# First-turn gathers for two looked-up tables, and a re-banked MLP tail in the last turn of the DLRM tower kernel

A Trainium2 kernel in raw Bass, reviewed for correctness before it was run.

## The reference

~~~python
import numpy as np
import jax
import jax.numpy as jnp
def _softmax(x, axis=-1):
    return jax.nn.softmax(x, axis=axis)
def _gelu(x):
    return jax.nn.gelu(x, approximate=True)
def _silu(x):
    return jax.nn.silu(x)
def _sigmoid(x):
    return jax.nn.sigmoid(x)
def _layernorm(x, axis=-1, eps=1e-05):
    m = jnp.mean(x, axis=axis, keepdims=True)
    v = jnp.var(x, axis=axis, keepdims=True)
    return (x - m) / jnp.sqrt(v + eps)
def _scatter_add(tgt, idx, src, axis=0):
    return tgt.at[idx].add(src)
def _segment_sum(src, seg, n):
    return jax.ops.segment_sum(src, seg, n)
kernel_name = 'mk_dlrm_tower_d1_rec_r8_a98112'
def setup_inputs(seed: int=0):
    np.random.seed(seed)
    _w = jnp.asarray
    def _rec_inputs():
        import jax
        import jax.numpy as jnp
        _tk = jax.random.key(seed)
        ids = jnp.stack([jax.random.randint(jax.random.fold_in(_tk, 200 + f), (2048,), 0, v, jnp.int32) for f, v in enumerate([1000, 1000, 1000, 1000, 1250, 1250, 125000, 1000, 1000, 1000, 1250, 12500, 1000, 1000, 1250, 12500, 1250, 1000, 1250, 1000, 1250, 12500, 1250, 1000, 1000, 12500])], axis=1)
        tbl_0 = 0.05 * jax.random.normal(jax.random.fold_in(_tk, 500 + 0), (1000, 128), jnp.float32)
        tbl_1 = 0.05 * jax.random.normal(jax.random.fold_in(_tk, 500 + 1), (1000, 128), jnp.float32)
        tbl_2 = 0.05 * jax.random.normal(jax.random.fold_in(_tk, 500 + 2), (1000, 128), jnp.float32)
        tbl_3 = 0.05 * jax.random.normal(jax.random.fold_in(_tk, 500 + 3), (1000, 128), jnp.float32)
        tbl_4 = 0.05 * jax.random.normal(jax.random.fold_in(_tk, 500 + 4), (1250, 128), jnp.float32)
        tbl_5 = 0.05 * jax.random.normal(jax.random.fold_in(_tk, 500 + 5), (1250, 128), jnp.float32)
        tbl_6 = 0.05 * jax.random.normal(jax.random.fold_in(_tk, 500 + 6), (125000, 128), jnp.float32)
        tbl_7 = 0.05 * jax.random.normal(jax.random.fold_in(_tk, 500 + 7), (1000, 128), jnp.float32)
        tbl_8 = 0.05 * jax.random.normal(jax.random.fold_in(_tk, 500 + 8), (1000, 128), jnp.float32)
        tbl_9 = 0.05 * jax.random.normal(jax.random.fold_in(_tk, 500 + 9), (1000, 128), jnp.float32)
        tbl_10 = 0.05 * jax.random.normal(jax.random.fold_in(_tk, 500 + 10), (1250, 128), jnp.float32)
        tbl_11 = 0.05 * jax.random.normal(jax.random.fold_in(_tk, 500 + 11), (12500, 128), jnp.float32)
        tbl_12 = 0.05 * jax.random.normal(jax.random.fold_in(_tk, 500 + 12), (1000, 128), jnp.float32)
        tbl_13 = 0.05 * jax.random.normal(jax.random.fold_in(_tk, 500 + 13), (1000, 128), jnp.float32)
        tbl_14 = 0.05 * jax.random.normal(jax.random.fold_in(_tk, 500 + 14), (1250, 128), jnp.float32)
        tbl_15 = 0.05 * jax.random.normal(jax.random.fold_in(_tk, 500 + 15), (12500, 128), jnp.float32)
        tbl_16 = 0.05 * jax.random.normal(jax.random.fold_in(_tk, 500 + 16), (1250, 128), jnp.float32)
        tbl_17 = 0.05 * jax.random.normal(jax.random.fold_in(_tk, 500 + 17), (1000, 128), jnp.float32)
        tbl_18 = 0.05 * jax.random.normal(jax.random.fold_in(_tk, 500 + 18), (1250, 128), jnp.float32)
        tbl_19 = 0.05 * jax.random.normal(jax.random.fold_in(_tk, 500 + 19), (1000, 128), jnp.float32)
        tbl_20 = 0.05 * jax.random.normal(jax.random.fold_in(_tk, 500 + 20), (1250, 128), jnp.float32)
        tbl_21 = 0.05 * jax.random.normal(jax.random.fold_in(_tk, 500 + 21), (12500, 128), jnp.float32)
        tbl_22 = 0.05 * jax.random.normal(jax.random.fold_in(_tk, 500 + 22), (1250, 128), jnp.float32)
        tbl_23 = 0.05 * jax.random.normal(jax.random.fold_in(_tk, 500 + 23), (1000, 128), jnp.float32)
        tbl_24 = 0.05 * jax.random.normal(jax.random.fold_in(_tk, 500 + 24), (1000, 128), jnp.float32)
        tbl_25 = 0.05 * jax.random.normal(jax.random.fold_in(_tk, 500 + 25), (12500, 128), jnp.float32)
        _rk = jax.random.fold_in(_tk, 7)
        r_dense_features = -0.000520686 + 1.00062 * jax.random.normal(jax.random.fold_in(_rk, 101), (2048, 128), jnp.float32)
        W_top1 = 0.0405887 * jax.random.normal(jax.random.fold_in(_tk, 801), (607, 512), jnp.float32)
        W_top2 = 0.0441942 * jax.random.normal(jax.random.fold_in(_tk, 802), (512, 256), jnp.float32)
        W_top3 = 0.0625 * jax.random.normal(jax.random.fold_in(_tk, 803), (256, 1), jnp.float32)
        b_top1 = jnp.zeros((512,), jnp.float32)
        b_top2 = jnp.zeros((256,), jnp.float32)
        return (r_dense_features, ids, tbl_0, tbl_1, tbl_2, tbl_3, tbl_4, tbl_5, tbl_6, tbl_7, tbl_8, tbl_9, tbl_10, tbl_11, tbl_12, tbl_13, tbl_14, tbl_15, tbl_16, tbl_17, tbl_18, tbl_19, tbl_20, tbl_21, tbl_22, tbl_23, tbl_24, tbl_25, W_top1, b_top1, W_top2, b_top2, W_top3)
    r_dense_features, ids, tbl_0, tbl_1, tbl_2, tbl_3, tbl_4, tbl_5, tbl_6, tbl_7, tbl_8, tbl_9, tbl_10, tbl_11, tbl_12, tbl_13, tbl_14, tbl_15, tbl_16, tbl_17, tbl_18, tbl_19, tbl_20, tbl_21, tbl_22, tbl_23, tbl_24, tbl_25, W_top1, b_top1, W_top2, b_top2, W_top3 = _rec_inputs()
    def _L0_rec_setup():
        import jax, jax.numpy as jnp
        import numpy as np
        B, F, D = (2048, 26, 128)
        key = jax.random.key(seed)
        k1, k2 = jax.random.split(key)
        dense_features = jax.random.normal(k1, (B, D), dtype=jnp.float32)
        sparse_features = jax.random.normal(k2, (B, F, D), dtype=jnp.float32)
        return {'dense_features': dense_features, 'sparse_features': sparse_features}
    _L0_rec_all = _L0_rec_setup()
    _L0_rec_in = {k: v for k, v in _L0_rec_all.items() if k in ()}
    del _L0_rec_all
    return {'r_dense_features': r_dense_features, 'ids': ids, 'tbl_0': tbl_0, 'tbl_1': tbl_1, 'tbl_2': tbl_2, 'tbl_3': tbl_3, 'tbl_4': tbl_4, 'tbl_5': tbl_5, 'tbl_6': tbl_6, 'tbl_7': tbl_7, 'tbl_8': tbl_8, 'tbl_9': tbl_9, 'tbl_10': tbl_10, 'tbl_11': tbl_11, 'tbl_12': tbl_12, 'tbl_13': tbl_13, 'tbl_14': tbl_14, 'tbl_15': tbl_15, 'tbl_16': tbl_16, 'tbl_17': tbl_17, 'tbl_18': tbl_18, 'tbl_19': tbl_19, 'tbl_20': tbl_20, 'tbl_21': tbl_21, 'tbl_22': tbl_22, 'tbl_23': tbl_23, 'tbl_24': tbl_24, 'tbl_25': tbl_25, 'W_top1': W_top1, 'b_top1': b_top1, 'W_top2': W_top2, 'b_top2': b_top2, 'W_top3': W_top3}
def reference(r_dense_features, ids, tbl_0, tbl_1, tbl_2, tbl_3, tbl_4, tbl_5, tbl_6, tbl_7, tbl_8, tbl_9, tbl_10, tbl_11, tbl_12, tbl_13, tbl_14, tbl_15, tbl_16, tbl_17, tbl_18, tbl_19, tbl_20, tbl_21, tbl_22, tbl_23, tbl_24, tbl_25, W_top1, b_top1, W_top2, b_top2, W_top3):
    import jax
    import jax.numpy as jnp
    def _L0_rec_ref(dense_features, sparse_features):
        import jax, jax.numpy as jnp
        import numpy as np
        B, F, D = (2048, 26, 128)
        combined = jnp.concatenate([dense_features[:, None, :], sparse_features], axis=1)
        interactions = jnp.einsum('bfd,bgd->bfg', combined, combined)
        iu0, iu1 = np.triu_indices(F + 1, k=1)
        interactions_flat = interactions[:, iu0, iu1]
        return jnp.concatenate([dense_features, interactions_flat], axis=1)
    e = jnp.stack([tbl_0[ids[:, 0]], tbl_1[ids[:, 1]], tbl_2[ids[:, 2]], tbl_3[ids[:, 3]], tbl_4[ids[:, 4]], tbl_5[ids[:, 5]], tbl_6[ids[:, 6]], tbl_7[ids[:, 7]], tbl_8[ids[:, 8]], tbl_9[ids[:, 9]], tbl_10[ids[:, 10]], tbl_11[ids[:, 11]], tbl_12[ids[:, 12]], tbl_13[ids[:, 13]], tbl_14[ids[:, 14]], tbl_15[ids[:, 15]], tbl_16[ids[:, 16]], tbl_17[ids[:, 17]], tbl_18[ids[:, 18]], tbl_19[ids[:, 19]], tbl_20[ids[:, 20]], tbl_21[ids[:, 21]], tbl_22[ids[:, 22]], tbl_23[ids[:, 23]], tbl_24[ids[:, 24]], tbl_25[ids[:, 25]]], axis=1)
    z = _L0_rec_ref(r_dense_features, e)
    z = z.reshape(z.shape[0], -1)
    h = jnp.concatenate([z, r_dense_features], axis=1)
    h = jnp.maximum(h @ W_top1 + b_top1, 0.0)
    h = jnp.maximum(h @ W_top2 + b_top2, 0.0)
    y = h @ W_top3
    return y
_drawn_inputs = setup_inputs
def setup_inputs(seed=0):
    import zlib
    import numpy as np
    out = dict(_drawn_inputs(seed))
    spreads = {'b_top1': (0.0, 0.1), 'b_top2': (0.0, 0.1)}
    factors = {}
    for name, (base, spread) in spreads.items():
        noise = np.random.default_rng([zlib.crc32(name.encode()), seed]).standard_normal(out[name].shape)
        drawn = base * np.exp(spread * noise) if base else spread * noise
        out[name] = jnp.asarray(drawn.astype(out[name].dtype))
    for name, factor in factors.items():
        out[name] = (out[name] * factor).astype(out[name].dtype)
    return out
~~~

## The kernel before

This version passed the check below.

~~~python
import concourse.bass as bass
from concourse import mybir
from contextlib import ExitStack
P = 128
D = 128
BATCH = 2048
TILES = BATCH // P
TURNS = TILES // 2
SPAN = 2 * P
TABLES = 26
SLOTS = TABLES + 1
TWICE = 4
PLACES = SLOTS + TWICE
LOOKUP_TABLES = [0, 1, 2, 3, 7, 8, 9]
LOOKUPS = len(LOOKUP_TABLES)
LOOKUP_ROWS = 1000
BLOCK = 125
BLOCKS = LOOKUP_ROWS // BLOCK
COUPLES = -(-LOOKUPS // 2)
HOTS = 4
HOT_WAIT = [LOOKUPS - max(u for u in range(LOOKUPS) if u % HOTS == t) for t in range(HOTS)]
HOT_WAIT = [w + t for t, w in enumerate(HOT_WAIT)] + [HOTS] * (LOOKUPS - HOTS)
GATHER_TABLES = [t for t in range(TABLES) if t not in LOOKUP_TABLES]
GATHERS = len(GATHER_TABLES)
ROW_SLOTS = 1 + GATHERS
PACK = 4
PACKS = -(-ROW_SLOTS // PACK)
QUADS = 4
GROUPS = P // QUADS
HALF = GROUPS // 2
ROWS = P // QUADS
TOP = ROWS // 2
COLS = 5
TERMS = COLS + 1
WHOLE_MOVES = [(2, 0, 0, 1, 5, PLACES), (3, 0, 5, 1, 2, PLACES), (3, 2, 23, 1, 3, PLACES),
               (0, 0, 13, 1, 5, PLACES), (1, 0, 18, 1, 5, PLACES)]
TOP_MOVES = [(3, 0, 12, 14, 2, TOP), (2, 0, 7, 1, 5, TOP)]
LAST_MOVE = (3, 1, 5, 1, 2, 6)
def pair_places():
    place = {}
    for r, to, col, step, count, rows in WHOLE_MOVES + TOP_MOVES + [LAST_MOVE]:
        for n in range(count):
            for p in range(rows):
                place[ROWS * r + p, to + n] = (p % SLOTS, col + n * step)
    of_pair = {}
    for at, (f, g) in place.items():
        if f != g:
            of_pair[min(f, g), max(f, g)] = at
    assert len(of_pair) == SLOTS * (SLOTS - 1) // 2
    return of_pair
HIDDEN1, HIDDEN2 = 512, 256
CHUNKS1, CHUNKS2 = HIDDEN1 // P, HIDDEN2 // P
STEPS = CHUNKS1 + CHUNKS2 + 1
WIDTH = BLOCKS * D
W_PLACES = 5
ITEMS = LOOKUPS + TERMS
assert TWICE == PACK and LOOKUPS * WIDTH <= SPAN * PLACES
T_PACKS = [[2, 3], [2, 3, 4]]
BANK_ORDER = ([("lookup", t) for t in range(HOTS)] + [("pack", 0, k) for k in T_PACKS[0]]
              + [("lookup", t) for t in range(HOTS, LOOKUPS)] + [("pack", 1, k) for k in T_PACKS[1]])
assert len(BANK_ORDER) % 2 == 0 and COUPLES % 2 == 0
def build(nc, dense, ids, lookup_ids, gather_tables, lookup_tables, w_terms, b1, w2, b2, w3, out):
    fp32, f32r, i32 = mybir.dt.float32, mybir.dt.float32r, mybir.dt.int32
    ACT = mybir.ActivationFunctionType
    ALU = mybir.AluOpType
    with ExitStack() as ctx:
        def sbuf(name, shape, dtype=fp32):
            return ctx.enter_context(nc.sbuf_tensor(name, shape, dtype))
        def psum(name, shape):
            return ctx.enter_context(nc.psum_tensor(name, shape, fp32))
        def sem(name):
            return ctx.enter_context(nc.semaphore(name))
        idx = [sbuf(f"idx{b}", [P, TABLES], i32) for b in range(2)]
        rows = [sbuf(f"rows{b}", [P, ROW_SLOTS, D]) for b in range(2)]
        vecT = sbuf("vecT", [P, SPAN, PLACES])
        terms_high = sbuf("terms_high", [P, TERMS, SPAN], f32r)
        terms_low = sbuf("terms_low", [P, TERMS, SPAN], f32r)
        h2 = sbuf("h2", [P, CHUNKS2, SPAN])
        y = sbuf("y", [1, SPAN])
        w1_high = sbuf("w1_high", [P, TERMS, HIDDEN1], f32r)
        w1_low = sbuf("w1_low", [P, TERMS, HIDDEN1], f32r)
        w_dense = sbuf("w_dense", [P, HIDDEN1])
        w2s = sbuf("w2s", [P, CHUNKS1, HIDDEN2])
        w3s = sbuf("w3s", [P, CHUNKS2])
        b1s = sbuf("b1s", [P, CHUNKS1])
        b2s = sbuf("b2s", [P, CHUNKS2])
        ident = sbuf("ident", [P, P])
        table_high = [sbuf(f"table_high{t}", [BLOCK, BLOCKS, D], f32r) for t in range(LOOKUPS)]
        table_low = [sbuf(f"table_low{t}", [BLOCK, BLOCKS, D], f32r) for t in range(LOOKUPS)]
        onehot = [sbuf(f"onehot{n}", [BLOCK, BLOCKS, SPAN], f32r) for n in range(HOTS)]
        row_number = sbuf("row_number", [P, BLOCKS])
        lids = sbuf("lids", [LOOKUPS, SPAN], i32)
        lidf = sbuf("lidf", [LOOKUPS, SPAN], f32r)
        pick = sbuf("pick", [LOOKUPS, LOOKUPS, P], f32r)
        terms = sbuf("terms", [P, TERMS, P])
        h1 = sbuf("h1", [P, CHUNKS1, SPAN])
        w_room = sbuf("w_room", [P, CHUNKS1, SPAN])
        psT = [psum(f"psT{n}", [P, 512]) for n in range(2)]
        psI = [psum(f"psI{n}", [P, 512]) for n in range(2)]
        psG = [psum(f"psG{n}", [P, 512]) for n in range(2)]
        psM = [psum(f"psM{n}", [P, 512]) for n in range(2)]
        idx_in = [sem(f"idx_in{b}") for b in range(2)]
        dense_in = [sem(f"dense_in{b}") for b in range(2)]
        gathered = [sem(f"gathered{b}") for b in range(2)]
        gathering = sem("gathering")
        constants_in = sem("constants_in")
        lids_in = sem("lids_in")
        lids_taken = sem("lids_taken")
        item_in = [sem(f"item_in{n}") for n in range(ITEMS)]
        ident_zeroed = sem("ident_zeroed")
        ident_ready = sem("ident_ready")
        row_number_ready = sem("row_number_ready")
        pick_ready = sem("pick_ready")
        w_dense_ready = sem("w_dense_ready")
        item_high = sem("item_high")
        item_low = sem("item_low")
        terms_zeroed = sem("terms_zeroed")
        whole_moved = sem("whole_moved")
        tops_moved = sem("tops_moved")
        ids_spread = sem("ids_spread")
        onehot_ready = sem("onehot_ready")
        looked_up = sem("looked_up")
        lookup_moved = sem("lookup_moved")
        pack_ready = sem("pack_ready")
        packs_moved = [sem("even_packs_moved"), sem("odd_packs_moved")]
        gram_ready = sem("gram_ready")
        gram_moved = sem("gram_moved")
        terms_high_ready = sem("terms_high_ready")
        terms_low_ready = sem("terms_low_ready")
        mlp_ready = sem("mlp_ready")
        mlp_moved = sem("mlp_moved")
        y_stored = sem("y_stored")
        block = ctx.enter_context(nc.Block())
        def bank(*use):
            if use in BANK_ORDER:
                return psT[BANK_ORDER.index(use) % 2]
            return psG[use[2] % 2]
        def pack_slots(k):
            return min(PACK, ROW_SLOTS - k * PACK)
        def item(n):
            flat = "p j n -> p (j n)"
            if n < LOOKUPS:
                raw = vecT[0:BLOCK, :, :].rearrange("p s v -> p (s v)")[:, n * WIDTH:(n + 1) * WIDTH]
                return raw, table_high[n][:, :, :].rearrange(flat), table_low[n][:, :, :].rearrange(flat)
            w = n - LOOKUPS
            return w_dense[:, :] if w == COLS else w_place(w), w1_high[:, w, :], w1_low[:, w, :]
        def w_place(w):
            half = CHUNKS1 // 2
            place = [h1[:, 0:half, :], h1[:, half:CHUNKS1, :], h2[:, :, :], w_room[:, 0:half, :],
                     w_room[:, half:CHUNKS1, :]][w % W_PLACES]
            return place.rearrange("p j n -> p (j n)")
        @block.sync
        def _(sp):
            def load_idx(turn, b):
                sp.dma_start(idx[b][:, :], ids[bass.ds(turn * SPAN + b * P, P), :]).then_inc(idx_in[b], 16)
            def load_dense(turn, b):
                sp.dma_start(rows[b][:, 0, :], dense[bass.ds(turn * SPAN + b * P, P), :]).then_inc(dense_in[b], 16)
            def load_lids(turn):
                sp.dma_start(lids[:, :], lookup_ids[:, bass.ds(turn * SPAN, SPAN)]).then_inc(lids_in, 16)
            load_idx(0, 0)
            load_lids(0)
            load_idx(0, 1)
            load_dense(0, 0)
            load_dense(0, 1)
            for n in range(ITEMS):
                if n < LOOKUPS:
                    src = lookup_tables[n].rearrange("(k p) d -> p k d", p=BLOCK)
                    sp.dma_start(item(n)[0].rearrange("p (k d) -> p k d", k=BLOCKS), src).then_inc(item_in[n], 16)
                else:
                    w = n - LOOKUPS
                    if w == COLS:
                        sp.dma_start(w_dense[:, :], w_terms[:, w, :]).then_inc(item_in[n], 16)
                        w += 1
                    if w >= W_PLACES:
                        sp.wait_ge(item_low, LOOKUPS + w - W_PLACES + 1)
                    sp.dma_start(w_place(w), w_terms[:, w, :]).then_inc(item_in[n], 16)
                if n == LOOKUPS - 1:
                    sp.wait_ge(lids_taken, 1)
                    load_lids(1)
                    sp.wait_ge(gathered[0], 16 * GATHERS)
                    load_idx(1, 0)
            def loads(turn, more, first=False):
                for b in range(2):
                    if not (b == 0 and first):
                        sp.wait_ge(gathered[b], turn * (16 * GATHERS))
                        load_idx(turn, b)
                    sp.wait_ge(pack_ready, turn * (2 * PACKS) - (1 - b) * PACKS)
                    load_dense(turn, b)
                    if b == 0 and more:
                        sp.wait_ge(lids_taken, turn + 1)
                        load_lids(turn + 1)
            loads(1, True, True)
            with sp.Fori(2, TURNS - 1) as turn:
                loads(turn, True)
            loads(TURNS - 1, False)
        @block.gpsimd
        def _(pool):
            def gather(b):
                for s, t in enumerate(gather_tables):
                    f = GATHER_TABLES[s]
                    pool.indirect_dma_start(
                        out=rows[b][:, 1 + s, :], out_offset=None, in_=t,
                        in_offset=bass.IndirectOffsetOnAxis(ap=idx[b][:, f:f + 1], axis=0),
                    ).then_inc(gathered[b], 16)
            pool.memset(ident[:, :], 0.0).then_inc(ident_zeroed, 1)
            pool.iota(row_number[:, :], pattern=[[BLOCK, BLOCKS]], base=0, channel_multiplier=1,
                      allow_small_or_imprecise_dtypes=True).then_inc(row_number_ready, 1)
            pool.memset(terms[:, :, :], 0.0).then_inc(terms_zeroed, 1)
            pool.wait_ge(ident_zeroed, 1)
            pool.affine_select(out=ident[:, :], in_=ident[:, :], compare_op=ALU.not_equal, fill=1.0,
                               base=0, pattern=[[-1, P]], channel_multiplier=1).then_inc(ident_ready, 1)
            pool.wait_ge(idx_in[0], 16)
            gather(0)
            pool.wait_ge(idx_in[1], 16)
            gather(1)
            with pool.Fori(1, TURNS) as turn:
                for b in range(2):
                    pool.wait_ge(idx_in[b], turn * 16 + 16)
                    pool.wait_ge(pack_ready, turn * (2 * PACKS) - (1 - b) * PACKS)
                    pool.sem_inc(gathering, 1)
                    gather(b)
        @block.tensor
        def _(pe):
            def spread_ids(turn, q, first=False):
                if q >= 2:
                    pe.wait_ge(onehot_ready, turn * LOOKUPS + 2 * (q - 1))
                elif not first:
                    pe.wait_ge(onehot_ready, turn * LOOKUPS - (LOOKUPS - 2 * (COUPLES - 1) if q == 0 else 0))
                for n in range(min(2, LOOKUPS - 2 * q)):
                    last = pe.matmul(psI[q % 2][:, n * SPAN:(n + 1) * SPAN], pick[:, 2 * q + n, :],
                                     lidf[:, :], start=True, stop=True)
                last.then_inc(ids_spread, 1)
            def wait_packs(turn, b, n):
                odd = (n - 1) % 2
                each = PACKS // 2 if odd else (PACKS + 1) // 2
                pe.wait_ge(packs_moved[odd], turn * (2 * each) + b * each + (n + 1) // 2)
            def bank_empty(turn, *use, first=False):
                if use not in BANK_ORDER:
                    b, k = use[1:]
                    if k >= PACK:
                        wait_packs(turn, b, k - PACK + 1)
                    elif b == 1 or not first:
                        pe.wait_ge(gram_moved, turn * 4 + 2 * b - 1 + k % 2)
                    return
                at = BANK_ORDER.index(use) - 2
                if at >= 0:
                    before = BANK_ORDER[at]
                    if before[0] == "lookup":
                        pe.wait_ge(lookup_moved, turn * LOOKUPS + before[1] + 1)
                    else:
                        wait_packs(turn, before[1], before[2] + 1)
            def look_up(turn, t, first=False):
                bank_empty(turn, "lookup", t)
                if first:
                    pe.wait_ge(item_low, t + 1)
                pe.wait_ge(onehot_ready, turn * LOOKUPS + t + 1)
                o = bank("lookup", t)[:, 0:SPAN]
                for k in range(BLOCKS):
                    hot = onehot[t % HOTS][:, k, :]
                    pe.matmul(o, table_high[t][:, k, :], hot, start=k == 0, stop=False)
                    last = pe.matmul(o, table_low[t][:, k, :], hot, start=False, stop=k == BLOCKS - 1)
                last.then_inc(looked_up, 1)
            def transpose(turn, b, first=False):
                pe.wait_ge(gathered[b], turn * (16 * GATHERS) + 16 * GATHERS)
                pe.wait_ge(dense_in[b], turn * 16 + 16)
                for k in range(PACKS):
                    bank_empty(turn, "pack", b, k, first=first)
                    for s in range(pack_slots(k)):
                        last = pe.transpose(bank("pack", b, k)[:, s * P:(s + 1) * P],
                                            rows[b][:, k * PACK + s, :], ident[:, :])
                    last.then_inc(pack_ready, 1)
            def gram(turn, b, half):
                if half == 0:
                    wait_packs(turn, b, PACKS - 1)
                    wait_packs(turn, b, PACKS)
                    pe.wait_ge(lookup_moved, turn * LOOKUPS + LOOKUPS)
                for g in range(HALF):
                    for s in range(QUADS):
                        at = b * P + GROUPS * s + HALF * half + g
                        last = pe.matmul(
                            psG[half][ROWS * s:ROWS * s + PLACES, g * SLOTS:(g + 1) * SLOTS],
                            vecT[:, at, :], vecT[:, at, 0:SLOTS], start=True, stop=True)
                last.then_inc(gram_ready, 1)
            def layer1(m, c):
                if c == 0:
                    pe.wait_ge(terms_high_ready, m * 2 + 2)
                if c >= 2:
                    pe.wait_ge(mlp_moved, m * STEPS + c - 1)
                w = slice(c * P, (c + 1) * P)
                o = psM[c % 2][:, 0:SPAN]
                for j in range(TERMS):
                    pe.matmul(o, w1_high[:, j, w], terms_high[:, j, :], start=j == 0, stop=False)
                    pe.matmul(o, w1_low[:, j, w], terms_high[:, j, :], start=False, stop=False)
                if c == 0:
                    pe.wait_ge(terms_low_ready, m * 2 + 2)
                for j in range(TERMS):
                    last = pe.matmul(o, w1_high[:, j, w], terms_low[:, j, :], start=False, stop=j == TERMS - 1)
                last.then_inc(mlp_ready, 1)
            def layer2(m, c):
                pe.wait_ge(mlp_moved, m * STEPS + CHUNKS1)
                for k in range(CHUNKS1):
                    last = pe.matmul(psM[c % 2][:, 0:SPAN], w2s[:, k, c * P:(c + 1) * P], h1[:, k, :],
                                     start=k == 0, stop=k == CHUNKS1 - 1)
                last.then_inc(mlp_ready, 1)
            def layer3(m):
                pe.wait_ge(mlp_moved, m * STEPS + CHUNKS1 + CHUNKS2)
                for k in range(CHUNKS2):
                    last = pe.matmul(psM[0][0:1, 0:SPAN], w3s[:, k:k + 1], h2[:, k, :],
                                     start=k == 0, stop=k == CHUNKS2 - 1)
                last.then_inc(mlp_ready, 1)
            pe.wait_ge(pick_ready, 1)
            pe.wait_ge(lids_taken, 1)
            spread_ids(0, 0, True)
            spread_ids(0, 1, True)
            look_up(0, 0, True)
            look_up(0, 1, True)
            spread_ids(0, 2)
            look_up(0, 2, True)
            look_up(0, 3, True)
            spread_ids(0, 3)
            pe.wait_ge(ident_ready, 1)
            transpose(0, 0, True)
            for t in range(HOTS, LOOKUPS):
                look_up(0, t, True)
            pe.wait_ge(lids_taken, 2)
            spread_ids(1, 0)
            spread_ids(1, 1)
            gram(0, 0, 0)
            gram(0, 0, 1)
            transpose(0, 1)
            spread_ids(1, 2)
            gram(0, 1, 0)
            gram(0, 1, 1)
            spread_ids(1, 3)
            pe.wait_ge(item_low, ITEMS)
            pe.wait_ge(constants_in, 16 * 4)
            def turn_up_to_packs(turn, more):
                for t in range(HOTS):
                    look_up(turn, t)
                transpose(turn, 0)
                look_up(turn, 4)
                look_up(turn, 5)
                layer1(turn - 1, 0)
                look_up(turn, 6)
                if more:
                    pe.wait_ge(lids_taken, turn + 2)
                    spread_ids(turn + 1, 0)
                    spread_ids(turn + 1, 1)
                gram(turn, 0, 0)
                layer1(turn - 1, 1)
                gram(turn, 0, 1)
                layer1(turn - 1, 2)
                layer1(turn - 1, 3)
                transpose(turn, 1)
            with pe.Fori(1, TURNS - 1) as turn:
                turn_up_to_packs(turn, True)
                layer2(turn - 1, 0)
                spread_ids(turn + 1, 2)
                gram(turn, 1, 0)
                layer2(turn - 1, 1)
                gram(turn, 1, 1)
                spread_ids(turn + 1, 3)
                layer3(turn - 1)
            last_turn = TURNS - 1
            turn_up_to_packs(last_turn, False)
            gram(last_turn, 1, 0)
            gram(last_turn, 1, 1)
            for m in range(last_turn - 1, last_turn + 1):
                if m == last_turn:
                    pe.wait_ge(mlp_moved, m * STEPS)
                    for c in range(CHUNKS1):
                        layer1(m, c)
                for c in range(CHUNKS2):
                    layer2(m, c)
                layer3(m)
        @block.vector
        def _(dve):
            def pack(turn, b, first=False):
                if not first:
                    dve.wait_ge(gram_moved, turn * 4 - 2 + 2 * b)
                for k in range(1, PACKS, 2):
                    n = pack_slots(k)
                    dve.wait_ge(pack_ready, turn * (2 * PACKS) + b * PACKS + k + 1)
                    dve.tensor_copy(vecT[:, b * P:(b + 1) * P, k * PACK:k * PACK + n],
                                    bank("pack", b, k)[:, 0:n * P].rearrange("d (s p) -> d p s", s=n))\
                       .then_inc(packs_moved[1], 1)
            def make_onehot(turn, t, first=False):
                dve.wait_ge(ids_spread, turn * COUPLES + t // 2 + 1)
                if not first:
                    dve.wait_ge(looked_up, turn * LOOKUPS + t + 1 - HOT_WAIT[t])
                for k in range(BLOCKS):
                    last = dve.tensor_scalar(onehot[t % HOTS][:, k, :],
                                             psI[(t // 2) % 2][0:BLOCK, (t % 2) * SPAN:(t % 2 + 1) * SPAN],
                                             row_number[0:BLOCK, k:k + 1], None, ALU.is_equal)
                last.then_inc(onehot_ready, 1)
            def low_item(n):
                raw, high, low = item(n)
                if n == ITEMS - 1:
                    dve.wait_ge(item_in[n], 2 * 16)
                    dve.tensor_tensor(w_dense[:, :], w_dense[:, :], w_place(COLS + 1), ALU.add)\
                       .then_inc(w_dense_ready, 1)
                dve.wait_ge(item_high, n + 1)
                dve.tensor_tensor(low, raw, high.bitcast(fp32), ALU.subtract).then_inc(item_low, 1)
            def low_terms(tile, b):
                dve.wait_ge(terms_high_ready, tile + 1)
                at = slice(b * P, (b + 1) * P)
                dve.tensor_tensor(terms_low[:, :, at], terms[:, :, :], terms_high[:, :, at].bitcast(fp32),
                                  ALU.subtract).then_inc(terms_low_ready, 1)
            dve.wait_ge(ident_ready, 1)
            dve.tensor_copy(pick[:, :, :],
                            ident[0:LOOKUPS, 0:LOOKUPS].unsqueeze(2).to_broadcast([LOOKUPS, LOOKUPS, P]))\
               .then_inc(pick_ready, 1)
            dve.wait_ge(lids_in, 16)
            dve.tensor_copy(lidf[:, :], lids[:, :]).then_inc(lids_taken, 1)
            dve.wait_ge(row_number_ready, 1)
            make_onehot(0, 0, True)
            make_onehot(0, 1, True)
            low_item(0)
            low_item(1)
            make_onehot(0, 2, True)
            for t in range(2, LOOKUPS):
                low_item(t)
            make_onehot(0, 3, True)
            make_onehot(0, 4)
            pack(0, 0, True)
            make_onehot(0, 5)
            make_onehot(0, 6)
            for n in range(LOOKUPS, ITEMS):
                low_item(n)
            make_onehot(1, 0)
            make_onehot(1, 1)
            pack(0, 1, True)
            low_terms(0, 0)
            make_onehot(1, 2)
            make_onehot(1, 3)
            def one_turn(turn, more):
                make_onehot(turn, 4)
                make_onehot(turn, 5)
                pack(turn, 0)
                low_terms(turn * 2 - 1, 1)
                make_onehot(turn, 6)
                if more:
                    make_onehot(turn + 1, 0)
                    make_onehot(turn + 1, 1)
                    make_onehot(turn + 1, 2)
                pack(turn, 1)
                low_terms(turn * 2, 0)
            with dve.Fori(1, TURNS - 1) as turn:
                one_turn(turn, True)
                make_onehot(turn + 1, 3)
            one_turn(TURNS - 1, False)
            low_terms(TURNS * 2 - 1, 1)
        @block.scalar
        def _(act):
            def take_lids(turn):
                act.wait_ge(lids_in, turn * 16 + 16)
                act.wait_ge(ids_spread, turn * COUPLES)
                act.activation(lidf[:, :], lids[:, :], ACT.Copy).then_inc(lids_taken, 1)
            def high_item(n):
                raw, high, _ = item(n)
                if n == ITEMS - 1:
                    act.wait_ge(w_dense_ready, 1)
                else:
                    act.wait_ge(item_in[n], 16)
                act.activation(high, raw, ACT.Copy).then_inc(item_high, 1)
            def move_lookup(turn, t):
                act.wait_ge(looked_up, turn * LOOKUPS + t + 1)
                act.activation(vecT[:, :, ROW_SLOTS + t], bank("lookup", t)[:, 0:SPAN], ACT.Copy)\
                   .then_inc(lookup_moved, 1)
            def pack(turn, b):
                for k in range(0, PACKS, 2):
                    n = pack_slots(k)
                    act.wait_ge(pack_ready, turn * (2 * PACKS) + b * PACKS + k + 1)
                    for to in [0, SLOTS] if k == 0 else [k * PACK]:
                        last = act.activation(vecT[:, b * P:(b + 1) * P, to:to + n],
                                              bank("pack", b, k)[:, 0:n * P].rearrange("d (s p) -> d p s", s=n),
                                              ACT.Copy)
                    last.then_inc(packs_moved[0], 1)
            def spread(turn, b, half, first=False):
                if half == 0 and not first:
                    act.wait_ge(terms_low_ready, turn * 2 + b)
                act.wait_ge(gram_ready, turn * 4 + 2 * b + half + 1)
                if half == 0:
                    act.activation(terms[:, COLS, :], vecT[:, b * P:(b + 1) * P, 0], ACT.Copy)
                def move(quadrants, moves):
                    for r, to, col, step, count, rows in moves:
                        for s in quadrants:
                            at = GROUPS * s + HALF * half
                            gram = psG[half][ROWS * s:ROWS * s + rows, 0:HALF * SLOTS]\
                                .rearrange("f (g v) -> f v g", v=SLOTS)
                            last = act.activation(
                                terms[ROWS * r:ROWS * r + rows, to:to + count, at:at + HALF],
                                gram[:, col:col + (count - 1) * step + 1:step, :], ACT.Copy)
                    return last
                quadrants = range(QUADS)
                done = turn * 4 + 2 * b + half + 1
                move(quadrants, WHOLE_MOVES[:3]).then_inc(whole_moved, 1)
                move(quadrants, WHOLE_MOVES[3:4])
                act.wait_ge(whole_moved, done)
                move(quadrants, TOP_MOVES).then_inc(tops_moved, 1)
                move(quadrants, WHOLE_MOVES[4:])
                act.wait_ge(tops_moved, done)
                move(quadrants, [LAST_MOVE]).then_inc(gram_moved, 1)
            def high_terms(turn, b, first=False):
                act.wait_ge(gram_moved, turn * 4 + 2 * b + 2)
                if not first:
                    act.wait_ge(mlp_ready, (turn - 1) * STEPS + CHUNKS1)
                act.activation(terms_high[:, :, b * P:(b + 1) * P], terms[:, :, :], ACT.Copy)\
                   .then_inc(terms_high_ready, 1)
            def relu1(m, c):
                act.wait_ge(mlp_ready, m * STEPS + c + 1)
                act.activation(h1[:, c, :], psM[c % 2][:, 0:SPAN], ACT.Relu, bias=b1s[:, c:c + 1])\
                   .then_inc(mlp_moved, 1)
            def relu2(m, c):
                act.wait_ge(mlp_ready, m * STEPS + CHUNKS1 + c + 1)
                act.activation(h2[:, c, :], psM[c % 2][:, 0:SPAN], ACT.Relu, bias=b2s[:, c:c + 1])\
                   .then_inc(mlp_moved, 1)
            def store_y(m):
                act.wait_ge(mlp_ready, m * STEPS + STEPS)
                act.wait_ge(y_stored, m * 16 + 16)
                act.activation(y[:, :], psM[0][0:1, 0:SPAN], ACT.Copy).then_inc(mlp_moved, 1)
                act.wait_ge(mlp_moved, m * STEPS + STEPS)
                act.dma_start(out[:, bass.ds(m * SPAN, SPAN)], y[:, :]).then_inc(y_stored, 16)
            act.sem_inc(y_stored, 16)
            act.dma_start(w3s[:, :], w3).then_inc(constants_in, 16)
            act.dma_start(b1s[:, :], b1).then_inc(constants_in, 16)
            act.dma_start(b2s[:, :], b2).then_inc(constants_in, 16)
            act.dma_start(w2s[:, :, :], w2.rearrange("(k p) n -> p k n", p=P)).then_inc(constants_in, 16)
            for n in range(LOOKUPS):
                high_item(n)
            act.wait_ge(item_low, LOOKUPS)
            for t in range(HOTS):
                move_lookup(0, t)
            take_lids(1)
            pack(0, 0)
            move_lookup(0, 4)
            for n in range(LOOKUPS, LOOKUPS + 3):
                high_item(n)
            move_lookup(0, 5)
            for n in range(LOOKUPS + 3, LOOKUPS + 5):
                high_item(n)
            for n in range(LOOKUPS + 5, ITEMS):
                high_item(n)
            move_lookup(0, 6)
            act.wait_ge(constants_in, 16 * 4)
            act.wait_ge(terms_zeroed, 1)
            spread(0, 0, 0, True)
            spread(0, 0, 1)
            pack(0, 1)
            high_terms(0, 0, True)
            spread(0, 1, 0)
            spread(0, 1, 1)
            high_terms(0, 1, True)
            def turn_up_to_packs(turn, more):
                pack(turn, 0)
                move_lookup(turn, 4)
                if more:
                    take_lids(turn + 1)
                move_lookup(turn, 5)
                relu1(turn - 1, 0)
                move_lookup(turn, 6)
                spread(turn, 0, 0)
                relu1(turn - 1, 1)
                spread(turn, 0, 1)
                relu1(turn - 1, 2)
                relu1(turn - 1, 3)
                pack(turn, 1)
                high_terms(turn, 0)
            for t in range(HOTS):
                move_lookup(1, t)
            with act.Fori(1, TURNS - 1) as turn:
                turn_up_to_packs(turn, True)
                relu2(turn - 1, 0)
                spread(turn, 1, 0)
                relu2(turn - 1, 1)
                spread(turn, 1, 1)
                high_terms(turn, 1)
                move_lookup(turn + 1, 0)
                store_y(turn - 1)
                for t in range(1, HOTS):
                    move_lookup(turn + 1, t)
            last_turn = TURNS - 1
            turn_up_to_packs(last_turn, False)
            spread(last_turn, 1, 0)
            spread(last_turn, 1, 1)
            high_terms(last_turn, 1)
            for m in range(last_turn - 1, last_turn + 1):
                if m == last_turn:
                    for c in range(CHUNKS1):
                        relu1(m, c)
                for c in range(CHUNKS2):
                    relu2(m, c)
                store_y(m)
            act.wait_ge(y_stored, 16 * (TURNS + 1))
def kernel(**inputs):
    import numpy as np
    import concourse.bacc as bacc
    from concourse.bass_utils import run_bass_kernel_spmd
    nc = bacc.Bacc("TRN2", target_bir_lowering=False, num_devices=1)
    arrays = {}
    def give(name, a):
        a = np.ascontiguousarray(a)
        arrays[name] = a
        return nc.dram_tensor(name, a.shape, mybir.dt.from_np(a.dtype), kind="ExternalInput").ap()
    vector_of_slot = [0] + [1 + t for t in GATHER_TABLES + LOOKUP_TABLES]
    w1 = np.asarray(inputs["W_top1"])
    n_pairs = SLOTS * (SLOTS - 1) // 2
    row_of_pair = {}
    for f in range(SLOTS):
        for g in range(f + 1, SLOTS):
            row_of_pair[f, g] = D + len(row_of_pair)
    w_terms = np.zeros((P, COLS + 2, HIDDEN1), w1.dtype)
    for (f, g), (partition, column) in pair_places().items():
        u, v = sorted((vector_of_slot[f], vector_of_slot[g]))
        w_terms[partition, column] = w1[row_of_pair[u, v]]
    w_terms[:, COLS] = w1[:D]
    w_terms[:, COLS + 1] = w1[D + n_pairs:]
    ids = np.asarray(inputs["ids"])
    out = nc.dram_tensor("y_out", (1, BATCH), mybir.dt.float32, kind="ExternalOutput").ap()
    build(nc,
          give("dense", inputs["r_dense_features"]), give("ids", ids),
          give("lookup_ids", ids[:, LOOKUP_TABLES].T),
          [give(f"tbl_{t}", inputs[f"tbl_{t}"]) for t in GATHER_TABLES],
          [give(f"tbl_{t}", inputs[f"tbl_{t}"]) for t in LOOKUP_TABLES],
          give("w_terms", w_terms),
          give("b1", np.asarray(inputs["b_top1"]).reshape(CHUNKS1, P).T),
          give("w2", inputs["W_top2"]),
          give("b2", np.asarray(inputs["b_top2"]).reshape(CHUNKS2, P).T),
          give("w3", np.asarray(inputs["W_top3"]).reshape(CHUNKS2, P).T),
          out)
    r = run_bass_kernel_spmd(nc, [arrays], core_ids=[0])
    return r.results[0]["y_out"].reshape(BATCH, 1)
~~~

## The change

The change shortens both ends of the pipeline. In the first turn, tables 5 and 6 of the lookup list are fetched by indirect DMA and transposed on the tensor engine, so their one-hot matmuls need not be waited for at start-up. In the last turn, layer 1 writes its four chunks to four PSUM banks that have fallen idle. Layer 3 of the previous turn runs between its high and low halves, and layer 2 starts on three chunks before the fourth is ready.

~~~diff
--- before.py
+++ after.py
@@ -22,8 +22,9 @@
 HOT_WAIT = [w + t for t, w in enumerate(HOT_WAIT)] + [HOTS] * (LOOKUPS - HOTS)
 GATHER_TABLES = [t for t in range(TABLES) if t not in LOOKUP_TABLES]
 GATHERS = len(GATHER_TABLES)
 ROW_SLOTS = 1 + GATHERS
+FIRST_GATHERED = [5, 6]
 PACK = 4
 PACKS = -(-ROW_SLOTS // PACK)
 QUADS = 4
 GROUPS = P // QUADS
@@ -70,9 +71,9 @@
             return ctx.enter_context(nc.psum_tensor(name, shape, fp32))
         def sem(name):
             return ctx.enter_context(nc.semaphore(name))
         idx = [sbuf(f"idx{b}", [P, TABLES], i32) for b in range(2)]
-        rows = [sbuf(f"rows{b}", [P, ROW_SLOTS, D]) for b in range(2)]
+        rows = [sbuf(f"rows{b}", [P, ROW_SLOTS + len(FIRST_GATHERED), D]) for b in range(2)]
         vecT = sbuf("vecT", [P, SPAN, PLACES])
         terms_high = sbuf("terms_high", [P, TERMS, SPAN], f32r)
         terms_low = sbuf("terms_low", [P, TERMS, SPAN], f32r)
         h2 = sbuf("h2", [P, CHUNKS2, SPAN])
@@ -101,8 +102,9 @@
         psM = [psum(f"psM{n}", [P, 512]) for n in range(2)]
         idx_in = [sem(f"idx_in{b}") for b in range(2)]
         dense_in = [sem(f"dense_in{b}") for b in range(2)]
         gathered = [sem(f"gathered{b}") for b in range(2)]
+        first_gathered = sem("first_gathered")
         gathering = sem("gathering")
         constants_in = sem("constants_in")
         lids_in = sem("lids_in")
         lids_taken = sem("lids_taken")
@@ -129,8 +131,9 @@
         terms_low_ready = sem("terms_low_ready")
         mlp_ready = sem("mlp_ready")
         mlp_moved = sem("mlp_moved")
         y_stored = sem("y_stored")
+        LAST_BANKS = psI + psT
         block = ctx.enter_context(nc.Block())
         def bank(*use):
             if use in BANK_ORDER:
                 return psT[BANK_ORDER.index(use) % 2]
@@ -208,11 +211,17 @@
             pool.memset(terms[:, :, :], 0.0).then_inc(terms_zeroed, 1)
             pool.wait_ge(ident_zeroed, 1)
             pool.affine_select(out=ident[:, :], in_=ident[:, :], compare_op=ALU.not_equal, fill=1.0,
                                base=0, pattern=[[-1, P]], channel_multiplier=1).then_inc(ident_ready, 1)
-            pool.wait_ge(idx_in[0], 16)
+            for b in range(2):
+                pool.wait_ge(idx_in[b], 16)
+                for n, t in enumerate(FIRST_GATHERED):
+                    f = LOOKUP_TABLES[t]
+                    pool.indirect_dma_start(
+                        out=rows[b][:, ROW_SLOTS + n, :], out_offset=None, in_=lookup_tables[t],
+                        in_offset=bass.IndirectOffsetOnAxis(ap=idx[b][:, f:f + 1], axis=0),
+                    ).then_inc(first_gathered, 16)
             gather(0)
-            pool.wait_ge(idx_in[1], 16)
             gather(1)
             with pool.Fori(1, TURNS) as turn:
                 for b in range(2):
                     pool.wait_ge(idx_in[b], turn * 16 + 16)
@@ -280,19 +289,21 @@
                         last = pe.matmul(
                             psG[half][ROWS * s:ROWS * s + PLACES, g * SLOTS:(g + 1) * SLOTS],
                             vecT[:, at, :], vecT[:, at, 0:SLOTS], start=True, stop=True)
                 last.then_inc(gram_ready, 1)
-            def layer1(m, c):
+            def layer1(m, c, bank=None, between=None):
                 if c == 0:
                     pe.wait_ge(terms_high_ready, m * 2 + 2)
-                if c >= 2:
+                if c >= 2 and bank is None:
                     pe.wait_ge(mlp_moved, m * STEPS + c - 1)
                 w = slice(c * P, (c + 1) * P)
-                o = psM[c % 2][:, 0:SPAN]
+                o = (psM[c % 2] if bank is None else bank)[:, 0:SPAN]
                 for j in range(TERMS):
                     pe.matmul(o, w1_high[:, j, w], terms_high[:, j, :], start=j == 0, stop=False)
                     pe.matmul(o, w1_low[:, j, w], terms_high[:, j, :], start=False, stop=False)
                 if c == 0:
+                    if between is not None:
+                        layer3(between)
                     pe.wait_ge(terms_low_ready, m * 2 + 2)
                 for j in range(TERMS):
                     last = pe.matmul(o, w1_high[:, j, w], terms_low[:, j, :], start=False, stop=j == TERMS - 1)
                 last.then_inc(mlp_ready, 1)
@@ -319,10 +330,16 @@
             look_up(0, 3, True)
             spread_ids(0, 3)
             pe.wait_ge(ident_ready, 1)
             transpose(0, 0, True)
-            for t in range(HOTS, LOOKUPS):
-                look_up(0, t, True)
+            look_up(0, 4, True)
+            pe.wait_ge(first_gathered, 16 * 2 * len(FIRST_GATHERED))
+            for n, t in enumerate(FIRST_GATHERED):
+                bank_empty(0, "lookup", t)
+                for b in range(2):
+                    last = pe.transpose(bank("lookup", t)[:, b * P:(b + 1) * P], rows[b][:, ROW_SLOTS + n, :],
+                                        ident[:, :])
+                last.then_inc(looked_up, 1)
             pe.wait_ge(lids_taken, 2)
             spread_ids(1, 0)
             spread_ids(1, 1)
             gram(0, 0, 0)
@@ -364,16 +381,22 @@
             last_turn = TURNS - 1
             turn_up_to_packs(last_turn, False)
             gram(last_turn, 1, 0)
             gram(last_turn, 1, 1)
-            for m in range(last_turn - 1, last_turn + 1):
-                if m == last_turn:
-                    pe.wait_ge(mlp_moved, m * STEPS)
-                    for c in range(CHUNKS1):
-                        layer1(m, c)
+            for c in range(CHUNKS2):
+                layer2(last_turn - 1, c)
+            for c in range(CHUNKS1):
+                layer1(last_turn, c, LAST_BANKS[c], last_turn - 1 if c == 0 else None)
+            pe.wait_ge(mlp_moved, last_turn * STEPS)
+            for chunks in (range(CHUNKS1 - 1), [CHUNKS1 - 1]):
+                pe.wait_ge(mlp_moved, last_turn * STEPS + chunks[-1] + 1)
                 for c in range(CHUNKS2):
-                    layer2(m, c)
-                layer3(m)
+                    for k in chunks:
+                        last = pe.matmul(psM[c % 2][:, 0:SPAN], w2s[:, k, c * P:(c + 1) * P], h1[:, k, :],
+                                         start=k == 0, stop=k == CHUNKS1 - 1)
+                    if k == CHUNKS1 - 1:
+                        last.then_inc(mlp_ready, 1)
+            layer3(last_turn)
         @block.vector
         def _(dve):
             def pack(turn, b, first=False):
                 if not first:
@@ -422,10 +445,9 @@
                 low_item(t)
             make_onehot(0, 3, True)
             make_onehot(0, 4)
             pack(0, 0, True)
-            make_onehot(0, 5)
-            make_onehot(0, 6)
+            dve.sem_inc(onehot_ready, len(FIRST_GATHERED))
             for n in range(LOOKUPS, ITEMS):
                 low_item(n)
             make_onehot(1, 0)
             make_onehot(1, 1)
@@ -506,11 +528,12 @@
                 if not first:
                     act.wait_ge(mlp_ready, (turn - 1) * STEPS + CHUNKS1)
                 act.activation(terms_high[:, :, b * P:(b + 1) * P], terms[:, :, :], ACT.Copy)\
                    .then_inc(terms_high_ready, 1)
-            def relu1(m, c):
+            def relu1(m, c, bank=None):
                 act.wait_ge(mlp_ready, m * STEPS + c + 1)
-                act.activation(h1[:, c, :], psM[c % 2][:, 0:SPAN], ACT.Relu, bias=b1s[:, c:c + 1])\
+                o = psM[c % 2] if bank is None else bank
+                act.activation(h1[:, c, :], o[:, 0:SPAN], ACT.Relu, bias=b1s[:, c:c + 1])\
                    .then_inc(mlp_moved, 1)
             def relu2(m, c):
                 act.wait_ge(mlp_ready, m * STEPS + CHUNKS1 + c + 1)
                 act.activation(h2[:, c, :], psM[c % 2][:, 0:SPAN], ACT.Relu, bias=b2s[:, c:c + 1])\
@@ -586,9 +609,9 @@
             high_terms(last_turn, 1)
             for m in range(last_turn - 1, last_turn + 1):
                 if m == last_turn:
                     for c in range(CHUNKS1):
-                        relu1(m, c)
+                        relu1(m, c, LAST_BANKS[c])
                 for c in range(CHUNKS2):
                     relu2(m, c)
                 store_y(m)
             act.wait_ge(y_stored, 16 * (TURNS + 1))
~~~

## The check

The check is the build for the chip, then a run in the instruction-level simulator with its race detector on. The run must end, and the outputs must be finite and agree with the reference within bounds. The ways it can end:

A. it passes
B. a data race: two accesses to the same memory (SBUF, PSUM or DRAM) that nothing orders, a PSUM bank conflict among them
C. a semaphore race: a wait that different increments can meet, or an increment or clear that is not ordered with a wait and can change what the wait sees
D. deadlock or hang: instructions wait on each other for ever, whether the build finds the cycle, the simulator stops, or the run times out
E. NaN or inf turns up in an output or on the way
F. wrong values: finite, but they differ from the reference by more than the check allows
G. a read of memory that was never written or still holds another tile's data, or an access out of bounds
H. the build refuses the kernel: no space, an operand or instruction that the hardware rules do not allow, or a check of the builder such as low-precision accumulation
I. the chip stops the program with an error

## The review, before the run

**Space.** `rows` grows by 2 × 1024 B per partition. All SBUF tensors sum to about 208,144 B, against about 208 KiB usable. PSUM still holds eight banks.

**First gathers, data.** `LOOKUP_TABLES[5]` and `[6]` are 8 and 9, matching `lookup_tables[t]` and the `idx` columns. Four DMAs × 16 = 64, and PE waits for `16 * 2 * len(FIRST_GATHERED)` = 64, so no partial count can pass. The new row slots are written only once. Transposed columns `b*P..` match the SPAN order of a lookup.

**First gathers, banks.** Lookup 5 is at position 7, so psT[1]. It waits for pack (0,3) through `packs_moved[1] >= 2`. Lookup 6 uses psT[0] and waits `lookup_moved >= 5`. `looked_up` still reaches 7 in turn 0, so `move_lookup` and `HOT_WAIT` keep their meaning.

**`idx` reuse (least trusted).** SP overwrites `idx[0]` after `sp.wait_ge(gathered[0], 16 * GATHERS)`, and `idx[1]` likewise. The first gathers also read `idx[b]` but increment `first_gathered`, for which SP never waits.
- What orders them is Pool program order: they are issued before `gather(0)` and `gather(1)`. The Trainium skill (DMA: Bandwidth & Descriptors) has Q7 cores compute SWDGE descriptors, so the indices should be consumed before later gathers are issued.
- If the detector charges the index read to the whole asynchronous DMA, with no order between DMAs of one queue, this is a data race.

**`dve.sem_inc(onehot_ready, 2)` (second doubt).** The count goes 5 → 7, which meets `spread_ids(1, 0)` at 6 and `spread_ids(1, 1)` at 7.
- psI[0]'s last reader is `make_onehot(0, 4)`, which PE has already awaited with `>= 5` in `look_up(0, 4)`. psI[1]'s last readers are covered by `>= 4`.
- If the increment could overtake `make_onehot(0, 4)`, 4 + 2 = 6 would release that lookup early. The Trainium skill (PSUM — Partial Sum Buffer) says a sequencer-only increment is no completion signal. The `pack_ready` waits in between do not imply that the one-hot is done.
- If the simulator retires a DVE stream in order, this is safe.

**No deadlock at start.** Pool needs only `idx_in`, both loaded early. ACT reaches `move_lookup(0, 4)` without needing the new transposes. The later `item_low` counts are unchanged.

**Last turn, banks.** `LAST_BANKS` is psI[0], psI[1], psT[0], psT[1].
- psI: no `spread_ids(8, ...)` is issued, and `look_up(7, 6)` waits `onehot_ready >= 56`, after every psI read.
- psT: `gram(7, 1, 0)` waits `packs_moved[1] >= 32` and `packs_moved[0] >= 48`, which are the final pack reads.

**Last turn, `mlp_ready`.** Layer 2 of turn 6 gives 47 and 48, `layer3(6)` gives 49, and layer 1 gives 50 to 53. The split layer 2 gives 54 and 55, and the final layer 3 gives 56. ACT waits for the same numbers in the same order.

**Last turn, `mlp_moved`.** `layer3(6)` needs 48. PE then waits 49, which is `store_y(6)` having read psM[0], before reusing it. The three-chunk pass waits 52 and the last chunk 53. `layer3(7)` waits 55.

**Accumulation.** `layer3` inside layer 1's open group uses psM[0], while the group is in psI[0]. The split layer 2 holds two groups open in separate banks, with `start` only at k = 0 and `stop` only at k = 3. The increment is skipped in the first pass because k ends at 2.

**h1, h2 and terms.** `relu1(7, 0)` at 50 follows the layer 2 reads of h1 (48). `relu2(7, 0)` at 54 follows the layer 3 read of h2 (49). `terms_high_ready` and `terms_low_ready` both reach 16.

**Unwritten data and numerics.** The skipped one-hots and unread psI columns are never consumed. The gathered rows are at least as exact as the high/low sum.

Every count closes. The two doubts turn on how Pool index reads and standalone increments are ordered, and issue order on their own queues covers both.

A 0.46, B 0.26, C 0.16, D 0.02, E 0.01, F 0.03, G 0.02, H 0.03, I 0.01

Forecast: A

## The result

The version failed with a semaphore race.

~~~text
SemaphoreRace: PE (I-529) waits for semaphore $135 onehot_ready >= 5, which can be met by DVE (I-2160) (incremented it to 5) and also by DVE (I-2165) (incremented it to 7): on hardware the wait may pass after either.
~~~

## The repair

A later version passed the same check. Against the failing version:

~~~diff
--- before.py
+++ after.py
@@ -446,8 +446,11 @@
             make_onehot(0, 3, True)
             make_onehot(0, 4)
             pack(0, 0, True)
+            for n in range(LOOKUPS, LOOKUPS + 3):
+                low_item(n)
+            dve.wait_ge(looked_up, LOOKUPS - len(FIRST_GATHERED))
             dve.sem_inc(onehot_ready, len(FIRST_GATHERED))
-            for n in range(LOOKUPS, ITEMS):
+            for n in range(LOOKUPS + 3, ITEMS):
                 low_item(n)
             make_onehot(1, 0)
             make_onehot(1, 1)
~~~

## Why

**The lines.** The change replaces `make_onehot(0, 5)` and `make_onehot(0, 6)` by a standalone increment after the pack:

`dve.sem_inc(onehot_ready, len(FIRST_GATHERED))`

It adds 2 so that later counts keep their old meaning.

**The arithmetic.** `make_onehot(0, 0)` to `make_onehot(0, 4)` raise `onehot_ready` to 1, 2, 3, 4 and 5, each through its last `tensor_scalar`. `pack(0, 0, True)` follows with k = 1 and k = 3, each a wait and a copy. Then the `sem_inc` raises the count from 5 to 7. If each call makes one instruction, four of them stand between I-2160 and I-2165. That fits the message: I-2160 is the last `tensor_scalar` of `make_onehot(0, 4)`, and I-2165 is the `sem_inc`.

The only turn-0 wait on PE for 5 is in `look_up(0, 4, True)`: `pe.wait_ge(onehot_ready, turn * LOOKUPS + t + 1)`. So I-529 is that wait.

**Why both can meet it.** Between `make_onehot(0, 4)` and the `sem_inc`, DVE waits only for `pack_ready` 2 and 4. Those come from `transpose(0, 0, True)`, which PE runs before `look_up(0, 4, True)`. Nothing makes DVE hold the `sem_inc` until PE has passed its wait.

Nor does anything make `make_onehot(0, 4)` complete first. A standalone increment runs on the sequencer and does not wait for dispatched engine work to finish. With the count still at 4, the `sem_inc` gives 6, and `>= 5` passes without the one-hot.

A surplus increment alone is not the offence. In the version before, `make_onehot(0, 5)` raised the count to 6 after waiting for `ids_spread >= 3` and `looked_up >= 2`, both of which PE raises before `look_up(0, 4, True)`, so it too could come before PE passed `>= 5`. That version passed. There both increments hung on DVE engine instructions, which complete in order. The message does not state this distinction; it is inferred from the two runs.

**The repair.** The line that states the cure is `dve.wait_ge(looked_up, LOOKUPS - len(FIRST_GATHERED))`, a wait for 5. The fifth increment of `looked_up` is on the last matmul of `look_up(0, 4, True)`, which stands after the wait for `onehot_ready >= 5`. While DVE is held, only `make_onehot(0, 4)` can bring the count to 5. The later waits for 6 and 7 in `spread_ids(1, 0)` and `spread_ids(1, 1)` then follow a completed one-hot. This cures the race and does not merely silence the check.

The three `low_item` calls moved ahead also imply this order. `low_item(LOOKUPS)` waits for `item_high` 8, which ACT raises only after `move_lookup(0, 4)` has waited for `looked_up >= 5`. If each wait holds DVE's stream where it stands, either the move or the wait alone would order the increment; neither was run alone. The split loop bounds only keep each item processed once.

No cycle arises. What PE needs from DVE up to the end of `look_up(0, 4, True)`, `pick_ready`, `lids_taken >= 1`, `item_low >= 5` and the one-hots, stands ahead of the moved calls and the new wait. ACT's lookup moves and even packs, which PE also needs, want nothing from DVE beyond `item_low >= 7`, and that too stands ahead of them.

**Not involved.** The gathers, the `idx` reuse, the first-turn transposes and the whole last turn are unchanged in the repaired version, which passed.

## On a chip

Yes, it could do harm: the Trainium skill (PSUM — Partial Sum Buffer) says a sequencer instruction's increment can fire while earlier engine instructions are still in flight. `look_up(0, 4, True)` could then read `onehot[0]` half rewritten, still holding blocks of table 0's one-hot. `spread_ids(1, 0)` is not exposed in the same way: before it, PE waits for `packs_moved[1] >= 2` for lookup 5's bank, and DVE raises that on a copy that follows `make_onehot(0, 4)` in its engine queue. Whether chip timing ever opens that window is not shown.

## The review in hindsight

The review found the line and the arithmetic. It named `dve.sem_inc(onehot_ready, 2)`, worked out that 4 + 2 = 6 would release the lookup early, cited the rule that a sequencer-only increment is no completion signal, and saw that the `pack_ready` waits do not help.

It then let the doubt go: "If the simulator retires a DVE stream in order, this is safe", and at the end "issue order on their own queues covers both". Issue order is exactly what the cited rule says is not enough, since a standalone increment waits for dispatch and not for completion. That in-order retirement was assumed, and no line of code supports it.

The question left unasked was whether any wait on DVE before the `sem_inc` proves that `look_up(0, 4, True)` has passed its wait. The only waits between are those in `pack(0, 0, True)`, and their producers precede that lookup on PE. So the cause was named but the letter chosen was A, with 0.16 on C.

Its least-trusted place, the `idx` reuse, was unchanged in the repaired version and drew no report.

## What to carry to other kernels

When a standalone semaphore increment replaces work that used to raise a count, list every wait at or below the count that the earlier increments reach (here 5) and check that each has provably passed, or that the instructions behind the earlier increments have provably completed, before the increment fires; for a wait above that count, which the increment can meet early (here 6, by 4 + 2), check that its waiter goes on only after those instructions have completed. Program order on the same engine does not prove either, because a sequencer increment does not wait for dispatched engine instructions to complete. The repair holds the increment behind a wait on something the waiter produces after its own wait. The kernel before had its increments on instructions of one engine, whose updates fire on completion; a change that moves an increment off such an instruction should be checked for the order it gives up.
